# A change to a kernel

A Trainium2 kernel in raw Bass. Each change is traced through the code before it is run; then its result is given, and at the end why.

## The inputs

From the reference program:

~~~python
kernel_name = 'mk_macaron_d1_jaxref_r4_a1d12e'
_drawn_inputs = setup_inputs
def setup_inputs(seed: int=0):
    np.random.seed(seed)
    _w = jnp.asarray
    def _L0_attn_setup():
        import jax, jax.numpy as jnp
        import numpy as np
        D_MODEL = 512
        key = jax.random.key(seed)
        kx, kw, kb = jax.random.split(key, 3)
        B, T, D = (4, 1024, D_MODEL)
        x = jax.random.normal(kx, (B, T, D), dtype=jnp.float32)
        scale = 1.0 / np.sqrt(D)
        W = jax.random.uniform(kw, (D, 3 * D), dtype=jnp.float32, minval=-scale, maxval=scale)
        b = jax.random.uniform(kb, (3 * D,), dtype=jnp.float32, minval=-scale, maxval=scale)
        return {'x': x, 'W': W, 'b': b}
    _L0_attn_in = _L0_attn_setup()
    def _L0_ffn_setup():
        import jax, jax.numpy as jnp
        import numpy as np
        EPS = 1e-06
        Q_B = 128.0
        def layer_norm(x):
            mean = jnp.mean(x, axis=-1, keepdims=True)
            var = jnp.var(x, axis=-1, keepdims=True)
            return (x - mean) / jnp.sqrt(var + EPS)
        def absmax_quant(x):
            gamma = jnp.max(jnp.abs(x), axis=-1, keepdims=True)
            x_hat = jnp.clip(x * Q_B / gamma, -Q_B + EPS, Q_B - EPS)
            return x_hat * gamma / Q_B
        def ternarize_weights(w):
            gamma = jnp.mean(jnp.abs(w))
            return jnp.sign(jnp.round(w / (gamma + EPS))) * gamma
        def bitlinear(x, w):
            xn = layer_norm(x)
            x_hat = xn + jax.lax.stop_gradient(absmax_quant(xn) - xn)
            w_hat = w + jax.lax.stop_gradient(ternarize_weights(w) - w)
            return jnp.einsum('bsd,od->bso', x_hat, w_hat)
        key = jax.random.key(seed)
        k1, k2, k3 = jax.random.split(key, 3)
        B, S, D = (4, 512, 512)
        x = jax.random.normal(k1, (B, S, D), dtype=jnp.float32)
        w_fc = jax.random.normal(k2, (4 * D, D), dtype=jnp.float32) / np.sqrt(D)
        w_proj = jax.random.normal(k3, (D, 4 * D), dtype=jnp.float32) / np.sqrt(4 * D)
        return {'x': x, 'w_fc': w_fc, 'w_proj': w_proj}
    _L0_ffn_in = _L0_ffn_setup()
    _d = {'L0_attn_x': _L0_attn_in['x'], 'L0_attn_W': _L0_attn_in['W'], 'L0_attn_b': _L0_attn_in['b'], 'L0_ffn_w_fc': _L0_ffn_in['w_fc'], 'L0_ffn_w_proj': _L0_ffn_in['w_proj']}
    _x0 = _d['L0_attn_x']
    _d['L0_attn_x'] = jax.random.normal(jax.random.fold_in(jax.random.key(seed), 1), (2, 2048, 512), dtype=_x0.dtype)
    del _x0
    return _d
def setup_inputs(seed=0):
    import zlib
    import numpy as np
    out = dict(_drawn_inputs(seed))
    spreads = {}
    factors = {'L0_attn_b': 8.0}
    for name, (base, spread) in spreads.items():
        noise = np.random.default_rng([zlib.crc32(name.encode()), seed]).standard_normal(out[name].shape)
        drawn = base * np.exp(spread * noise) if base else spread * noise
        out[name] = jnp.asarray(drawn.astype(out[name].dtype))
    for name, factor in factors.items():
        out[name] = (out[name] * factor).astype(out[name].dtype)
    return out
~~~

## The kernel

This version passes the check below. Parts that the changes do not touch are left out, as marked.

~~~python
from contextlib import ExitStack
import concourse.bass as bass
from concourse import mybir
F32 = mybir.dt.float32
F16 = mybir.dt.float16
ALU = mybir.AluOpType
ACT = mybir.ActivationFunctionType
AX = mybir.AxisListType
P = 128
EPS_LN = 1e-5
EPS_BIT = 1e-6
XS = 2048.0
US = 1024.0
GS = 2.0 ** -5
TS = GS * US
def wait(eng, sem, value):
    if isinstance(value, int) and value <= 0:
        return
    eng.wait_ge(sem, value)
def macaron_kernel(nc, x, WT, W, b, wfT, wpT, out):
    NB, T, D = x.shape
    F = wfT.shape[1]
    DC = D // P
    FB = F // P
    SUB = 4
    TOK = SUB * P
    NT = NB * T // TOK
    TPB = T // TOK
    LAG = 4
    STEPS = FB
    NS = NT * SUB
# ... lines 32 to 38 left out
    with ExitStack() as ctx:
        def sb(name, shape, dt=F32):
            return ctx.enter_context(nc.sbuf_tensor(name, shape, dt))
        def sem(name):
            return ctx.enter_context(nc.semaphore(name))
        X = sb("X", [P, NS, D])
# ... lines 45 to 47 left out
        qT = sb("qT", [P, 2, 2, DC, P], F16)
        G2 = sb("G2", [P, LAG, 2, TOK], F16)
        U = sb("U", [P, 2, 2, DC, D], F16)
        Gacc = sb("Gacc", [P, DC, D])
# ... lines 52 to 61 left out
        scratch = sb("scratch", [P, 10240])
        def region(a, n, dt=F32):
            r = scratch[:, a:a + n]
            return r.bitcast(dt) if dt != F32 else r
        hl = region(0, 2048, F16).rearrange("p (h s d) -> p h s d", h=2, s=SUB)
        hlA = region(2048, 2048, F16).rearrange("p (h s d) -> p h s d", h=2, s=SUB)
        hlQ = region(4096, 2048, F16).rearrange("p (h s d) -> p h s d", h=2, s=SUB)
        gf = region(6144, 1024).rearrange("p (r t) -> p r t", r=2)
        sq = region(7168, 1024).rearrange("p (r t) -> p r t", r=2)
        vb = region(8192, 1024).rearrange("p (r t) -> p r t", r=2)
        ub = region(9216, 1024).rearrange("p (r t) -> p r t", r=2)
        sums = G2[:].rearrange("p a h t -> p (a h t)").bitcast(F32).rearrange("p (r t) -> p r t", r=4)
        Wst = [region(a, 1536).rearrange("p (j d) -> p j d", j=3) for a in (2048, 0)]
        GH = region(6144, 2048, F16).rearrange("p (h c d) -> p h c d", h=2, c=DC)
        term = [region(a, 512) for a in (3584, 1536, 9216)]
        wf_st = X[:, 4 * SUB:8 * SUB, :].rearrange("p (c s) d -> p c (s d)", c=DC)
        wp_st = [X[:, 2 * SUB:4 * SUB, :], region(2048, 4096).rearrange("p (c d) -> p c d", d=D)]
        WT_st = X[:, 4 * SUB:6 * SUB, :]
        W_st = X[:, 6 * SUB:8 * SUB, :].rearrange("p (c j) d -> p c j d", c=DC)
        def small(name, *shape):
            return sb(name, [P, *shape])
        st = small("st", SUB, 6)
# ... lines 84 to 96 left out
        mu = small("mu", DC)
        bcol = small("bcol", 12)
        acol, babs, ra, bn, raS = (small(n, 8) for n in ("acol", "babs", "ra", "bn", "raS"))
        red = small("red", 24)
# ... lines 101 to 103 left out
        def bank(name):
            return ctx.enter_context(nc.psum_tensor(name, [P, 512], F32))
        H = [bank("H0"), bank("H1")]
        A = [bank(f"A{s}") for s in range(SUB)]
        S = [bank("S0"), bank("S1")]
        QB = S + H
# ... lines 110 to 113 left out
        s_wst = [sem("Wchunk_loaded0"), sem("Wchunk_loaded1")]
# ... lines 115 to 122 left out
        ub_chain, ub_diag, ub_row, ub_prod, ub_hi, ub_lo = (
            sem(n) for n in ("u_chain", "u_diag", "u_row", "u_prod", "u_hi", "u_lo"))
        ln_stat, ln_aggr, ln_pre, ln_pow, ln_r, ln_v, ln_hi, ln_lo = (
            {k: sem(f"{n}{k}") for k in "FAQ"} for n in
            ("ln_stat", "ln_aggr", "ln_pre", "ln_pow", "ln_r", "ln_v", "ln_hi", "ln_lo"))
        ln_mean = {k: sem(f"ln_mean{k}") for k in "FA"}
        t_ready, t_saved = sem("t_ready"), sem("t_saved")
        h_ready, gelu_done, sq_done, hi_done, lo_done, acc_done, acc_one, proj_done = (
            sem(n) for n in ("h_ready", "gelu_done", "sq_done", "hi_done", "lo_done", "acc_done",
                             "acc_one", "proj_done"))
        stat_ready, post_step, post_pre, post_pow, p_sub, x_pre, x_sub = (
            sem(n) for n in ("stat_ready", "post_step", "post_pre", "post_pow", "p_sub", "x_pre", "x_sub"))
        gram_ready, gram_saved = sem("gram_ready"), sem("gram_saved")
        mu_saved = sem("mu_saved")
        qt_ready, qt_saved, q_ready, q_mul, q_add, q_saved = (
            sem(n) for n in ("qt_ready", "qt_saved", "q_ready", "q_mul", "q_add", "q_saved"))
        g_hi, g_lo, g_zero, gt_ready, gt_saved = (sem(n) for n in ("g_hi", "g_lo", "g_zero", "gt_ready", "gt_saved"))
        gu_ready, gu_saved, qd, red_ready, red_chain, s_pow, s_diag, s_row, s_saved = (
            sem(n) for n in ("gu_ready", "gu_saved", "quad_chain", "red_ready", "red_chain",
                             "s_pow", "s_diag", "s_row", "s_saved"))
        mw_ready = sem("mu_W_ready")
        qt, red_saved = sem("quad_term"), sem("red_saved")
        thr_p, sc_chain, sc_one = sem("thr_p"), sem("sc_chain"), sem("sc_one")
        POST = 9
        QN = 1 + 3 * (DC - 1)
        RC = 15
        block = ctx.enter_context(nc.Block())
        @block.sync
        def _(sp):
            sp.dma_start(X[:, 0:SUB, :], x_v[:, 0:SUB, :]).then_inc(s_x[0], 16)
            for c in range(DC):
                sp.dma_start(wf_st[:, c, :], wf_v[:, c, :]).then_inc(s_wf[c], 16)
            for c in range(4):
                sp.dma_start(wp_st[c // 2][:, 4 * (c % 2):4 * (c % 2) + 4, :],
                             wp_v[:, 4 * c:4 * c + 4, :]).then_inc(s_wp[c], 16)
            with nc.allow_non_contiguous_dma(reason="the bias, one element per partition"):
                sp.dma_start(bcol[:], b_v).then_inc(s_b, 16)
            sp.dma_start(X[:, SUB:2 * SUB, :], x_v[:, SUB:2 * SUB, :]).then_inc(s_x[1], 16)
            sp.wait_ge(tern_f, 4)
            sp.dma_start(WT_st, WT_v[:, 0:8, :]).then_inc(s_WT, 16)
            sp.dma_start(W_st, W_v[:, :, 0:2 * D].rearrange("p c (j d) -> p c j d", j=2)).then_inc(s_W, 16)
            sp.wait_ge(tern_p, 4)
            for t in (2, 3):
                sp.dma_start(X[:, t * SUB:(t + 1) * SUB, :],
                             x_v[:, t * SUB:(t + 1) * SUB, :]).then_inc(s_x[t], 16)
            sp.wait_ge(ub_prod, 8)
            for t in range(4, NT):
                sp.dma_start(X[:, t * SUB:(t + 1) * SUB, :],
                             x_v[:, t * SUB:(t + 1) * SUB, :]).then_inc(s_x[t], 16)
            for o in range(NB):
                for c in range(DC):
                    if c == 0:
                        sp.wait_ge(gram_ready, DC * TPB * (o + 1))
                    if c == 1:
                        sp.wait_ge(t_ready, SUB * (TPB * (o + 1) + 2))
                    if c >= 2:
                        sp.wait_ge(gu_saved, 2 * (DC * o + c - 1))
                        sp.wait_ge(mw_ready, DC * o + c - 1)
                    sp.dma_start(Wst[c % 2], W_v[:, DC - 1 - c, :].rearrange("p (j d) -> p j d", j=3)
                                 ).then_inc(s_wst[c % 2], 16)
            with sp.Fori(0, NT - 1) as m:
                sp.wait_ge(x_sub, SUB * (m + NT + 1))
                sp.dma_start(out_v[:, bass.ts(m, SUB), :], X[:, bass.ts(m, SUB), :]).then_inc(out_stored, 16)
            for s in range(SUB):
                r = (NT - 1) * SUB + s
                sp.wait_ge(x_sub, SUB * (2 * NT - 1) + s + 1)
                sp.dma_start(out_v[:, r, :], X[:, r, :]).then_inc(out_stored, 16)
            sp.wait_ge(out_stored, 16 * (NT - 1 + SUB))
        @block.gpsimd
        def _(pool):
            nc.gpsimd.memset(half[:], -0.5).then_inc(const_ready, 1)
            nc.gpsimd.memset(ones32[:], 1.0).then_inc(const_ready, 1)
            nc.gpsimd.memset(ones16[:], 1.0).then_inc(const_ready, 1)
            nc.gpsimd.memset(id32[:], 0.0).then_inc(const_ready, 1)
            nc.gpsimd.memset(id16[:], 0.0).then_inc(const_ready, 1)
            pool.wait_ge(const_ready, 5)
            for m in (id32, id16):
                nc.gpsimd.affine_select(out=m[:], in_=m[:], compare_op=ALU.not_equal, fill=1.0, base=0,
                                        pattern=[[-1, P]], channel_multiplier=1).then_inc(const_ready, 1)
            def rsqrt(dst, src, pre, done, k, per=1):
                pool.wait_ge(pre, per * (k + 1))
                nc.gpsimd.tensor_tensor(dst[:], src[:], half[:], ALU.pow).then_inc(done, 1)
            def tile(n, gram, nxt):
                if gram:
                    rsqrt(pwA, veA, ln_pre["A"], ln_pow["A"], n - 1)
                if nxt:
                    rsqrt(pw, ve, ln_pre["F"], ln_pow["F"], n + 1)
                rsqrt(pwP, veP, post_pre, post_pow, n)
            rsqrt(pw, ve, ln_pre["F"], ln_pow["F"], 0)
            tile(0, False, True)
            with pool.Fori(1, TPB + 1) as n:
                tile(n, True, True)
            rsqrt(ip, prod, red_chain, s_pow, 0, RC)
            with pool.Fori(TPB + 1, NT - 1) as n:
                tile(n, True, True)
            with pool.Fori(NT - 1, NT + 1) as n:
                tile(n, True, True)
            rsqrt(ip, prod, red_chain, s_pow, 1, RC)
            with pool.Fori(NT + 1, NT + 3) as n:
                tile(n, False, True)
            with pool.Fori(NT + 3, 2 * NT - 1) as n:
                tile(n, False, True)
            tile(2 * NT - 1, False, False)
        @block.tensor
        def _(pe):
            def transposes(i, k, src, sm_lo, dst_bank, done, chunk=0):
                ps = dst_bank[:].bitcast(F16).rearrange("p (h c t) -> p h c t", h=2, c=DC)
                pe.wait_ge(sm_lo, SUB * k + i + 1)
                for h in range(2):
                    for c in range(DC):
                        last = nc.tensor.transpose(ps[:, h, c, :], src[:, h, i, c * P:(c + 1) * P], id16[:])
                last.then_inc(done, 1)
            def fc(n, b):
                B = FB * n + b
                wait(pe, gelu_done, B - 1)
                for c in range(DC):
                    for h in range(2):
                        last = nc.tensor.matmul(H[b % 2][:], wf[:, c, b * P:(b + 1) * P], xT[:, h, c, :],
                                                start=(c == 0 and h == 0), stop=(c == DC - 1 and h == 1))
                last.then_inc(h_ready, 1)
            def proj(n, b):
                pe.wait_ge(lo_done, FB * n + b + 1)
                if b == 0:
                    wait(pe, x_sub, SUB * n)
                for s in range(SUB):
                    for h in range(2):
                        last = nc.tensor.matmul(A[s][:], G2[:, b % LAG, h, s * P:(s + 1) * P], wp[:, b, :],
                                                start=(b == 0 and h == 0), stop=(b == FB - 1 and h == 1))
                    if b == FB - 1:
                        last.then_inc(p_sub, 1)
                if b < FB - 1:
                    last.then_inc(proj_done, 1)
            def gram(n, m):
                if m == 0:
                    pe.wait_ge(ln_lo["A"], SUB * n)
                if m < 2 and n_has_q[0]:
                    pe.wait_ge(q_mul, SUB * (n - (NT - 1)) + 3 + m)
# ... lines 260 to 276 left out
            def q_transpose(n, s):
                m = n - (NT - 1)
                if s >= 2:
                    pe.wait_ge(q_mul, SUB * m + s - 1)
                transposes(s, m, hlQ, ln_lo["Q"], S[s % 2], qt_ready)
            def q_product(n, s):
                m = n - (NT - 1)
                pe.wait_ge(qt_saved, SUB * m + s + 1)
                for c in range(DC):
                    for i, (l, r) in enumerate(((0, 0), (0, 1), (1, 0))):
                        last = nc.tensor.matmul(S[s % 2][:], qT[:, s % 2, l, c, :], U[:, 0, r, c, :],
                                                start=(c == 0 and i == 0), stop=(c == DC - 1 and i == 2))
                last.then_inc(q_ready, 1)
            n_has_q = [False]
            def tile(n, with_gram, with_q, nxt, hooks=None):
                n_has_q[0] = with_q
                if with_q:
                    pe.wait_ge(post_step, POST * (n - 1) + 4)
                    q_transpose(n, 0)
                    pe.wait_ge(t_saved, SUB * n + 2)
                    q_transpose(n, 1)
                for b in range(LAG):
                    if b == 0:
                        pe.wait_ge(t_saved, SUB * (n + 1))
                    if hooks:
                        hooks(b)
                    fc(n, b)
                    if with_q and b in (1, 2):
                        q_product(n, b - 1)
                for b in range(LAG, STEPS):
                    if hooks:
                        hooks(b)
                    fc(n, b)
                    if hooks and (b - LAG) % 4 == 0:
                        pe.wait_ge(tern_p, (b - LAG) // 4 + 1)
                    proj(n, b - LAG)
                    if with_q:
                        if b in (5, 6):
                            q_transpose(n, b - 3)
                        if b in (7, 8):
                            q_product(n, b - 5)
                    if with_gram and 10 <= b < 14:
                        gram(n, b - 10)
                for i in range(SUB):
                    if hooks and i == 0:
                        pe.wait_ge(tern_p, 4)
                    if i == 3:
                        stats(n, nxt)
                    proj(n, FB - LAG + i)
                    if nxt and i < 2:
                        if i == 0:
                            if with_gram:
                                pe.wait_ge(gram_saved, DC * n)
                            if with_q:
                                pe.wait_ge(q_mul, SUB * (n - (NT - 2)))
                            if hooks:
                                pe.wait_ge(tsum_saved, 1)
                        else:
                            pe.wait_ge(gelu_done, FB * (n + 1))
                        for j in (2 * i, 2 * i + 1):
                            transposes(j, n + 1, hl, ln_lo["F"], QB[j], t_ready)
            def stats(n, nxt):
                pe.wait_ge(acc_done, FB * (n + 1))
                if nxt:
                    pe.wait_ge(t_saved, SUB * (n + 1) + 1)
                for j, a in enumerate((acc1, acc2)):
                    for s in range(SUB):
                        last = nc.tensor.matmul(S[0][:, SUB * j + s:SUB * j + s + 1], a[:, s * P:(s + 1) * P],
                                                ones32[:, 0:1], start=True, stop=True)
                last.then_inc(stat_ready, 1)
            def quad(o, n):
                pe.wait_ge(g_lo, DC * (o + 1))
                pe.wait_ge(t_saved, SUB * (n + 2))
                pe.wait_ge(post_step, POST * n + 4)
                for h in range(2):
                    ps = S[h][:].bitcast(F16)
                    k = 0
                    for i in range(DC - 1):
                        for j in range(i + 1, DC):
                            last = nc.tensor.transpose(ps[:, k * P:(k + 1) * P], GH[:, h, i, j * P:(j + 1) * P],
                                                       id16[:])
                            k += 1
                    last.then_inc(gt_ready, 1)
                for g in range(DC):
                    m = DC - 1 - g
                    if g == 1:
                        pe.wait_ge(gt_saved, 2 * (o + 1))
                    for j, r in ((1, 0), (0, 1)):
                        r += 2 if g % 2 == 0 else 0
                        if g >= 2:
                            pe.wait_ge(gu_saved, 2 * (DC * o + g - 2) + r % 2 + 1)
                        for c in reversed(range(DC)) if g else range(DC):
                            first_c = DC - 1 if g else 0
                            last_c = DC - 1 - first_c
                            for i, (l, h) in enumerate(((0, 0), (0, 1), (1, 0))):
                                last = nc.tensor.matmul(QB[r][:], GH[:, l, c, m * P:(m + 1) * P], U[:, j, h, c, :],
                                                        start=(c == first_c and i == 0),
                                                        stop=(c == last_c and i == 2))
                        last.then_inc(gu_ready, 1)
                    if g:
                        mu_w(o, g - 1, n)
                mu_w(o, DC - 1, n)
                pe.wait_ge(qd, QN * (o + 1))
                for r in range(3):
                    a = sums[:, r, :]
                    for c in range(DC):
                        last = nc.tensor.matmul(S[0][:, DC * r + c:DC * r + c + 1], a[:, c * P:(c + 1) * P],
                                                ones32[:, 0:1], start=True, stop=True)
                last.then_inc(red_ready, 1)
                pe.wait_ge(red_saved, 2 * (o + 1))
            def mu_w(o, g, n):
                m = DC - 1 - g
                if g == 0:
                    pe.wait_ge(x_sub, SUB * n + 1)
                pe.wait_ge(s_wst[g % 2], 16 * (2 * o + g // 2 + 1))
                for i, j in enumerate((1, 2, 0)):
                    for c in range(DC):
                        r = (g * 3 + i) * DC + c
                        last = nc.tensor.matmul(A[0][:, r:r + 1], Wst[g % 2][:, j, c * P:(c + 1) * P],
                                                mu[:, m:m + 1], start=True, stop=True)
                last.then_inc(mw_ready, 1)
            def rows(o, n):
                pe.wait_ge(t_saved, SUB * (n + 2))
                pe.wait_ge(post_step, POST * n + 4)
                for j in range(2):
                    pe.wait_ge(s_diag, 2 * o + j + 1)
                    for c in range(DC):
                        last = nc.tensor.matmul(S[j][:, c * P:(c + 1) * P], ones32[:], diag[:, j, c, :],
                                                start=True, stop=True)
                    last.then_inc(s_row, 1)
                pe.wait_ge(s_saved, 2 * (o + 1))
            pe.wait_ge(const_ready, 7)
            for i in range(SUB):
                transposes(i, 0, hl, ln_lo["F"], QB[i], t_ready)
            pe.wait_ge(abs_dve, 2)
            pe.wait_ge(abs_act, 2)
            nc.tensor.matmul(A[1][:, 0:4], ones32[:], absum[:, 0, :], start=True, stop=True
                             ).then_inc(total_ready, 1)
            def first(b):
# ... lines 416 to 454 left out
        def _(act):
            def ln_wait(kind, k, half, before=None):
                if half:
                    act.wait_ge(ln_lo[kind], SUB * k + 2)
                else:
                    if kind == "F":
                        act.wait_ge(ln_r["F"], 4 * (k + 1))
                    elif kind == "A":
                        act.wait_ge(ln_r["A"], 2 * (k + 1))
                    if before:
                        act.wait_ge(*before)
            def ln_rows(kind, k, t, dst, half):
                buf = ub if kind == "Q" else vb
                for s in (2 * half, 2 * half + 1):
                    if kind == "F":
                        nb, r = nbF[:, s:s + 1], rf[:, s:s + 1]
                    else:
                        nb, r = nbA[:, bass.ds(SUB * t + s, 1)], rA[:, bass.ds(SUB * t + s, 1)]
                    nc.scalar.activation(buf[:, s % 2, :], X[:, SUB * t + s, :], ACT.Identity, bias=nb, scale=r
                                         ).then_inc(ln_v[kind], 1)
                for s in (2 * half, 2 * half + 1):
                    act.wait_ge(ln_v[kind], SUB * k + s + 1)
                    nc.scalar.activation(dst[:, 0, s, :], buf[:, s % 2, :], ACT.Copy).then_inc(ln_hi[kind], 1)
            def save_transposed(i, k, dst, ready, done):
                act.wait_ge(ready, SUB * k + i + 1)
                nc.scalar.activation(dst, QB[i][:].bitcast(F16).rearrange("p (h c t) -> p h c t", h=2, c=DC),
                                     ACT.Copy).then_inc(done, 1)
            def save_q(m, s):
                act.wait_ge(qt_ready, SUB * m + s + 1)
                if s >= 2:
                    act.wait_ge(q_ready, SUB * m + s - 1)
                nc.scalar.activation(qT[:, s % 2], S[s % 2][:].bitcast(F16).rearrange(
                    "p (h c t) -> p h c t", h=2, c=DC), ACT.Copy).then_inc(qt_saved, 1)
            def gelu(n, b):
                B = FB * n + b
                act.wait_ge(h_ready, B + 1)
                wait(act, acc_done, B - 1)
                nc.scalar.activation(gf[:, b % 2, :], H[b % 2][:], ACT.Gelu, scale=hscale[:, 0:1]
                                     ).then_inc(gelu_done, 1)
            def split(n, b, rows):
                B = FB * n + b
# ... lines 496 to 507 left out
            def tile(n, with_gram, with_q, nxt, hooks=None, next_q=True):
                m = n - (NT - 1)
                t = n + 1 - NT if with_q else n + 1
                for b in range(STEPS + 1):
                    if with_q and b == 0:
                        save_q(m, 0)
                        save_q(m, 1)
                    if b < STEPS:
                        gelu(n, b)
                    rows = []
                    if with_q and next_q and b in (10, 12):
                        rows = ["Q", m + 1, m + 1, hlQ, (b - 10) // 2, (q_saved, SUB * (m + 1))]
                    if with_gram and b in (4, 6):
                        rows = ["A", n - 1, n - 1, hlA, (b - 4) // 2, (ln_lo["F"], SUB * (n + 1))]
                    if nxt and b in (11, 13):
                        rows = ["F", n + 1, t, hl, (b - 11) // 2,
                                (ln_lo["A"], SUB * n) if with_gram else (ln_lo["F"], SUB * (n + 1))]
                    if b:
                        split(n, b - 1, rows)
                    if rows:
                        ln_rows(*rows[:-1])
                    if hooks:
                        hooks(b)
                    if with_q:
                        if b in (6, 7):
                            save_q(m, b - 4)
                if nxt:
                    for i in range(SUB):
                        if i == 0:
                            act.wait_ge(h_ready, FB * (n + 1))
                        save_transposed(i, n + 1, xT[:, :, :, i * P:(i + 1) * P], t_ready, t_saved)
# ... lines 539 to 557 left out
            def first(b):
                if 9 <= b < 13:
                    for i in (2 * (b - 9), 2 * (b - 9) + 1):
                        act.wait_ge(ub_prod, i + 1)
                        nc.scalar.activation(U[:, i // 4, 0, i % 4, :], ub[:, i % 2, :], ACT.Copy
                                             ).then_inc(ub_hi, 1)
            act.wait_ge(s_x[1], 16)
            tile(0, False, False, True, first)
            for t in range(2, NT):
                act.wait_ge(s_x[t], 16)
            with act.Fori(1, TPB + 1) as n:
                tile(n, True, False, True)
            def quad(o):
                act.wait_ge(gt_ready, 2 * o + 1)
                k = 0
                for i in range(DC - 1):
                    w = DC - 1 - i
                    last = nc.scalar.activation(
                        GH[:, 0, i + 1:DC, i * P:(i + 1) * P],
                        S[0][:].bitcast(F16)[:, k * P:(k + w) * P].rearrange("p (c d) -> p c d", c=w), ACT.Copy)
                    k += w
                last.then_inc(gt_saved, 1)
            quad(0)
            with act.Fori(TPB + 1, NT - 1) as n:
                tile(n, True, False, True)
            for j in range(2):
                ln_wait("Q", 0, j)
                ln_rows("Q", 0, 0, hlQ, j)
            with act.Fori(NT - 1, NT + 1) as n:
                tile(n, True, True, True)
            quad(1)
            with act.Fori(NT + 1, NT + 3) as n:
                tile(n, False, True, True)
# ... lines 591 to 595 left out
        def _(dve):
            V = nc.vector
            def ln_stats(kind, k, s, row):
                V.bn_stats((st if kind == "F" else stA)[:, s, :], X[:, row, :]).then_inc(ln_stat[kind], 1)
            def ln_var(kind, k, t):
                stats = st if kind == "F" else stA
# ... lines 602 to 615 left out
                    V.tensor_scalar(veA[:], vtot[:], 1.0 / D, EPS_LN, ALU.mult, ALU.add).then_inc(ln_pre["A"], 1)
# ... lines 617 to 623 left out
                    V.tensor_scalar(rA[:, bass.ts(t, SUB)], pwA[:], XS, None, ALU.mult).then_inc(ln_r["A"], 1)
# ... lines 625 to 630 left out
                    V.tensor_tensor(zz[:], rz[:], vtot[:], ALU.mult).then_inc(ln_r["F"], 1)
                    dve.wait_ge(ln_r["F"], 4 * k + 2)
                    dve.wait_ge(ln_pow["F"], k + 1)
                    V.scalar_tensor_tensor(rf[:], pw[:], XS, zz[:], ALU.mult, ALU.mult).then_inc(ln_r["F"], 1)
                    dve.wait_ge(ln_r["F"], 4 * k + 3)
                    dve.wait_ge(ln_mean["F"], k + 1)
                    V.scalar_tensor_tensor(nbF[:], mF[:], -1.0, rf[:], ALU.mult, ALU.mult).then_inc(ln_r["F"], 1)
            def ln_low(kind, k, s, dst):
                buf = ub if kind == "Q" else vb
                dve.wait_ge(ln_hi[kind], SUB * k + s + 1)
                dve.wait_ge(ln_v[kind], SUB * k + s + 1)
                V.tensor_tensor(dst[:, 1, s, :], buf[:, s % 2, :], dst[:, 0, s, :], ALU.subtract
                                ).then_inc(ln_lo[kind], 1)
            def ln_lows(kind, k, half, dst):
                ln_low(kind, k, 2 * half, dst)
                ln_low(kind, k, 2 * half + 1, dst)
            def hidden(n, b):
                B = FB * n + b
# ... lines 649 to 693 left out
            def post_product(n, t, pair):
                for s in (2 * pair, 2 * pair + 1):
                    row = SUB * t + s
                    dve.wait_ge(x_pre, SUB * n + s + 1)
                    dve.wait_ge(p_sub, SUB * n + s + 1)
                    V.scalar_tensor_tensor(X[:, row, :], A[s][:], cP[:, s:s + 1], X[:, row, :],
                                           ALU.mult, ALU.add).then_inc(x_sub, 1)
            def gram_add(n, m):
                dve.wait_ge(gram_ready, DC * (n - 1) + m + 1)
                w = D - m * P
                if m == DC - 1:
                    V.scalar_tensor_tensor(mu[:], S[m % 2][:, 256:256 + DC], TS / XS, mu[:],
                                           ALU.mult, ALU.add).then_inc(mu_saved, 1)
                V.scalar_tensor_tensor(Gacc[:, m, m * P:D], S[m % 2][:, 0:w], GS / XS / XS, Gacc[:, m, m * P:D],
                                       ALU.mult, ALU.add).then_inc(gram_saved, 1)
            def q_add_rows(n, s):
                m = n - (NT - 1)
                row = SUB * m + s
                k = SUB * m + s
                dve.wait_ge(q_ready, k + 1)
                if s >= 2:
                    dve.wait_ge(q_saved, k - 1)
                V.tensor_tensor(ub[:, s % 2, :], S[s % 2][:], Srow[:], ALU.mult).then_inc(q_mul, 1)
                V.tensor_tensor(X[:, row, :], X[:, row, :], Brow[:], ALU.add).then_inc(q_add, 1)
                dve.wait_ge(q_mul, k + 1)
                dve.wait_ge(q_add, k + 1)
                V.tensor_tensor(X[:, row, :], X[:, row, :], ub[:, s % 2, :], ALU.add).then_inc(q_saved, 1)
            def tile(n, with_gram, with_q, nxt, hooks=None, next_q=True, post=True):
                m = n - (NT - 1)
                t = n + 1 - NT if with_q else n + 1
                t_last = n - 1 if with_gram else n - 1 - NT
                if post:
                    post_rows(n - 1, t_last)
                for b in range(STEPS):
                    if with_gram and b < 2:
                        dve.wait_ge(x_sub, SUB * (n - 1) + 2 * (b + 1))
                    if with_q and b in (5, 9):
                        dve.wait_ge(q_saved, SUB * m + (2 if b == 5 else 4))
                    if nxt and b == 10:
                        ln_scale("F", n + 1, t)
                    hidden(n, b)
                    if post and b == 0:
                        post_product(n - 1, t_last, 1)
                    if hooks:
                        hooks(b)
                    if with_q:
                        if next_q and b in (10, 12):
                            ln_lows("Q", m + 1, (b - 10) // 2, hlQ)
                        if b in (2, 3, 7, 8):
                            q_add_rows(n, (2, 3, 7, 8).index(b))
                    if with_gram:
                        if b < 2:
                            for s in (2 * b, 2 * b + 1):
                                ln_stats("A", n - 1, s, SUB * (n - 1) + s)
                        if b == 1:
                            ln_var("A", n - 1, n - 1)
                        if b == 2:
                            ln_scale("A", n - 1, n - 1)
                        if b in (4, 6):
                            ln_lows("A", n - 1, (b - 4) // 2, hlA)
                        if 10 <= b < 14:
                            gram_add(n, b - 10)
                    if nxt:
                        s01, s23 = (5, 9) if with_q else (7, 8)
                        if b in (s01, s23):
                            for s in ((0, 1) if b == s01 else (2, 3)):
                                ln_stats("F", n + 1, s, SUB * t + s)
                        if b == s23:
                            ln_var("F", n + 1, t)
                        if b in (11, 13):
                            ln_lows("F", n + 1, (b - 11) // 2, hl)
                post_scalars(n)
            V.memset(Gacc[:], 0.0).then_inc(g_zero, 1)
            V.memset(mu[:], 0.0).then_inc(g_zero, 1)
            dve.wait_ge(s_x[0], 16)
            for s in range(SUB):
# ... lines 770 to 778 left out
            def thresholds(j, total):
                dve.wait_ge(total_ready, j + 1)
                V.tensor_reduce(gam[:, j:j + 1], total, AX.X, ALU.add).then_inc(scal, 1)
                dve.wait_ge(scal, 1 if j == 0 else 7)
                V.tensor_scalar(gam[:, j:j + 1], gam[:, j:j + 1], 1.0 / (D * F), None, ALU.mult).then_inc(scal, 1)
                dve.wait_ge(scal, 2 if j == 0 else 8)
                V.tensor_scalar(theta[:, j, 0:1], gam[:, j:j + 1], EPS_BIT, 0.5, ALU.add, ALU.mult
                                ).then_inc(neg_ready, 1)
                V.tensor_scalar(theta[:, j, 1:2], gam[:, j:j + 1], EPS_BIT, -0.5, ALU.add, ALU.mult
                                ).then_inc(neg_ready, 1)
                dve.wait_ge(neg_ready, 2 * (j + 1))
            def ternary(j, i, src, dst, below, done):
                V.tensor_scalar(below, src, theta[:, j, 1:2], None, ALU.is_lt).then_inc(done[0], 1)
                dve.wait_ge(done[0], i + 1)
                V.scalar_tensor_tensor(dst, src, theta[:, j, 0:1], below, ALU.is_gt, ALU.subtract
                                       ).then_inc(done[1], 1)
# ... lines 795 to 816 left out
            def first(b):
                if b == 0:
                    dve.wait_ge(total_ready, 2)
                    V.tensor_reduce(gam[:, 1:2], A[0][:, 0:4], AX.X, ALU.add).then_inc(scal, 1)
                    dve.wait_ge(scal, 7)
                    V.tensor_scalar(gam[:, 1:2], gam[:, 1:2], 1.0 / (D * F), None, ALU.mult).then_inc(scal, 1)
# ... lines 823 to 870 left out
            def first_all(b):
                first_low(b)
                first(b)
                if b == 12:
                    dve.wait_ge(tsum_ready, 1)
                    V.tensor_copy(Tsum[:], S[1][:]).then_inc(tsum_saved, 1)
            def first_low(b):
                if 8 <= b < 12:
                    for i in (2 * (b - 8), 2 * (b - 8) + 1):
                        dve.wait_ge(ub_hi, i + 1)
                        V.tensor_tensor(U[:, i // 4, 1, i % 4, :], ub[:, i % 2, :], U[:, i // 4, 0, i % 4, :],
                                        ALU.subtract).then_inc(ub_lo, 1)
            dve.wait_ge(s_x[1], 16)
            tile(0, False, False, True, first_all, post=False)
            for t in range(2, NT):
                dve.wait_ge(s_x[t], 16)
            dve.wait_ge(g_zero, 2)
            dve.wait_ge(tsum_saved, 1)
            with dve.Fori(1, TPB + 1) as n:
                tile(n, True, False, True)
            def quad(o, n):
                dve.wait_ge(gram_saved, DC * TPB * (o + 1))
                for m in range(DC):
                    V.tensor_copy(GH[:, 0, m, m * P:D], Gacc[:, m, m * P:D]).then_inc(g_hi, 1)
                for m in range(DC):
                    dve.wait_ge(g_hi, DC * o + m + 1)
                    V.tensor_tensor(GH[:, 1, m, m * P:D], Gacc[:, m, m * P:D], GH[:, 0, m, m * P:D],
                                    ALU.subtract).then_inc(g_lo, 1)
                dve.wait_ge(gt_ready, 2 * (o + 1))
                k = 0
                for i in range(DC - 1):
                    w = DC - 1 - i
                    last = V.tensor_copy(GH[:, 1, i + 1:DC, i * P:(i + 1) * P],
                                         S[1][:].bitcast(F16)[:, k * P:(k + w) * P].rearrange("p (c d) -> p c d", c=w))
                    k += w
                last.then_inc(gt_saved, 1)
                post_rows(n, n % NT)
                post_product(n, n % NT, 1)
                for g in range(DC):
                    m = DC - 1 - g
                    r = 2 if g % 2 == 0 else 0
                    dve.wait_ge(s_wst[g % 2], 16 * (2 * o + g // 2 + 1))
                    wq_, wk_, wv_ = (Wst[g % 2][:, j, :] for j in range(3))
                    dve.wait_ge(gu_ready, 2 * (DC * o + g) + 1)
                    if g == 0:
                        V.tensor_tensor(sums[:, 0, :], QB[r][:], wk_, ALU.mult).then_inc(qd, 1)
                        V.tensor_tensor(sums[:, 1, :], QB[r][:], wv_, ALU.mult).then_inc(gu_saved, 1)
                        dve.wait_ge(gu_ready, 2 * (DC * o + g) + 2)
                        V.tensor_tensor(sums[:, 2, :], QB[r + 1][:], wq_, ALU.mult).then_inc(gu_saved, 1)
                    else:
                        dve.wait_ge(qd, QN * o + 3 * g - 2)
                        V.tensor_tensor(term[0], QB[r][:], wk_, ALU.mult).then_inc(qt, 1)
                        V.tensor_tensor(term[1], QB[r][:], wv_, ALU.mult).then_inc(gu_saved, 1)
                        dve.wait_ge(qt, (DC - 1) * o + g)
                        V.tensor_tensor(sums[:, 0, :], sums[:, 0, :], term[0], ALU.add).then_inc(qd, 1)
                        dve.wait_ge(gu_ready, 2 * (DC * o + g) + 2)
                        V.tensor_tensor(term[2], QB[r + 1][:], wq_, ALU.mult).then_inc(gu_saved, 1)
                        dve.wait_ge(gu_saved, 2 * (DC * o + g) + 1)
                        V.tensor_tensor(sums[:, 1, :], sums[:, 1, :], term[1], ALU.add).then_inc(qd, 1)
                        dve.wait_ge(gu_saved, 2 * (DC * o + g) + 2)
                        V.tensor_tensor(sums[:, 2, :], sums[:, 2, :], term[2], ALU.add).then_inc(qd, 1)
                dve.wait_ge(red_ready, o + 1)
                V.tensor_copy(red[:, 0:3 * DC], S[0][:, 0:3 * DC]).then_inc(red_saved, 1)
                V.tensor_reduce(red[:, 3 * DC:6 * DC].rearrange("p (r a) -> p r a", a=1),
                                A[0][:, 0:3 * DC * DC].rearrange("p (g r) -> p r g", g=DC), AX.X, ALU.add
                                ).then_inc(red_saved, 1)
                V.memset(Gacc[:], 0.0).then_inc(g_zero, 1)
                V.memset(mu[:], 0.0).then_inc(g_zero, 1)
                dve.wait_ge(g_zero, 2 * (o + 2))
            def quad_scale(o):
                def chain(ins):
                    c0[0] += 1
                    ins.then_inc(red_chain, 1)
                    dve.wait_ge(red_chain, c0[0])
                def chain_v(ins):
                    c1[0] += 1
                    ins.then_inc(sc_chain, 1)
                    dve.wait_ge(sc_chain, c1[0])
                c0, c1 = [RC * o], [5 * o]
                dve.wait_ge(red_saved, 2 * (o + 1))
                kk_, kv_, qq_, mk, mv, mq = (red[:, DC * i:DC * (i + 1)] for i in range(6))
                bq, bk, bv = (bcol[:, DC * i:DC * (i + 1)] for i in range(3))
                n_q, n_k = bn[:, 0:DC], bn[:, DC:2 * DC]
                r_q, r_k = ra[:, 0:DC], ra[:, DC:2 * DC]
                chain(V.tensor_tensor(mk, mk, r_k, ALU.mult))
                chain(V.scalar_tensor_tensor(k1[:], n_k, float(T * TS), mk, ALU.mult, ALU.add))
                chain(V.tensor_tensor(mq, mq, r_q, ALU.mult))
                chain(V.scalar_tensor_tensor(q1[:], n_q, float(T * TS), mq, ALU.mult, ALU.add))
                chain(V.tensor_tensor(kk[:], bk, mk, ALU.mult))
                chain(V.tensor_tensor(kk[:], kk[:], kk_, ALU.add))
                chain(V.tensor_tensor(qq[:], bq, mq, ALU.mult))
                chain(V.tensor_tensor(qq[:], qq[:], qq_, ALU.add))
                chain(V.tensor_tensor(k2[:], bk, k1[:], ALU.mult))
                chain(V.tensor_tensor(kk[:], kk[:], k2[:], ALU.add))
                chain(V.tensor_tensor(q2[:], bq, q1[:], ALU.mult))
                chain(V.tensor_tensor(qq[:], qq[:], q2[:], ALU.add))
                chain(V.tensor_tensor(kk[:], kk[:], r_k, ALU.mult))
                chain(V.tensor_tensor(qq[:], qq[:], r_q, ALU.mult))
                chain(V.tensor_tensor(prod[:], kk[:], qq[:], ALU.mult))
                chain_v(V.tensor_tensor(kv[:], bv, k1[:], ALU.mult))
                chain_v(V.tensor_tensor(kv[:], kv[:], kv_, ALU.add))
                chain_v(V.tensor_tensor(k2[:], n_k, mv, ALU.mult))
                chain_v(V.tensor_tensor(kv[:], kv[:], k2[:], ALU.add))
                dve.wait_ge(s_pow, o + 1)
                chain_v(V.tensor_tensor(sc2[:], kv[:], ip[:], ALU.mult))
                V.tensor_scalar(scol[:], sc2[:], 1.0 / (XS * US), None, ALU.mult).then_inc(sc_one, 1)
                V.tensor_tensor(bsc[:], sc2[:], n_q, ALU.mult).then_inc(sc_one, 1)
                dve.wait_ge(sc_one, 2 * (o + 1))
                for j, col in ((0, scol), (1, bsc)):
                    for c in range(DC):
                        last = V.tensor_scalar(diag[:, j, c, :], id32[:], col[:, c:c + 1], None, ALU.mult)
                    last.then_inc(s_diag, 1)
            def quad_rows(o):
                for j, row in ((0, Srow), (1, Brow)):
                    dve.wait_ge(s_row, 2 * o + j + 1)
                    V.tensor_copy(row[:], S[j][:]).then_inc(s_saved, 1)
                dve.wait_ge(s_saved, 2 * (o + 1))
# ... lines 988 to 1008 left out
def kernel(L0_attn_x, L0_attn_W, L0_attn_b, L0_ffn_w_fc, L0_ffn_w_proj):
# ... lines 1010 to 1021 left out
    args = [nc.dram_tensor(n, a.shape, F32, kind="ExternalInput").ap() for n, a in arrays.items()]
    out = nc.dram_tensor("out", arrays["x"].shape, F32, kind="ExternalOutput").ap()
# ... lines 1024 to 1026 left out
~~~

## The check

Each version is built for the chip and then run in the instruction-level simulator with its race detector on. The run must end, and the outputs must be finite and agree with the reference within bounds. A version can fail by a data race, a semaphore race, a deadlock, NaN or inf, wrong values, a read of memory that it has not written, or a refusal by the build. The simulator fills memory that was never written with NaN and refuses most reads of bytes that still belong to an earlier tile. The race detector takes semaphore waits and drains, with what follows from them, as order. Queue order serves between TensorE's matmuls and transposes, except in the row-tile case below; on another engine it does not order a compute instruction's write after an earlier compute instruction's read, whatever the distance. It also counts as data races, when nothing orders them, two engines on one PSUM bank and 32-partition quadrant, reads included; two matmuls from different row tiles of one tiling mode into one bank and quadrant; and two Pool instructions in which different Q7 cores both read or both write the same 16 partitions, the cores being counted from each operand's start partition. A wait on an engine's compute instruction covers its earlier compute instructions. Most reads of SBUF or PSUM bytes last written under another tensor's name are refused, padding included.

## Change 1, to the kernel above

~~~diff
--- before.py
+++ after.py
@@ -71,6 +71,10 @@
         vb = region(8192, 1024).rearrange("p (r t) -> p r t", r=2)
         ub = region(9216, 1024).rearrange("p (r t) -> p r t", r=2)
         sums = G2[:].rearrange("p a h t -> p (a h t)").bitcast(F32).rearrange("p (r t) -> p r t", r=4)
+        more = region(8192, 1024).rearrange("p (r t) -> p r t", r=2)
+        mu_sum = [sums[:, 3, :], more[:, 0, :], more[:, 1, :]]
+        qT32 = qT[:].rearrange("p a h c t -> p (a h c t)").bitcast(F32)
+        mu_term = [qT32[:, 0:512], qT32[:, 512:1024], region(9728, 512)]
         Wst = [region(a, 1536).rearrange("p (j d) -> p j d", j=3) for a in (2048, 0)]
         GH = region(6144, 2048, F16).rearrange("p (h c d) -> p h c d", h=2, c=DC)
         term = [region(a, 512) for a in (3584, 1536, 9216)]
@@ -140,7 +144,7 @@
         gu_ready, gu_saved, qd, red_ready, red_chain, s_pow, s_diag, s_row, s_saved = (
             sem(n) for n in ("gu_ready", "gu_saved", "quad_chain", "red_ready", "red_chain",
                              "s_pow", "s_diag", "s_row", "s_saved"))
-        mw_ready = sem("mu_W_ready")
+        mw_prod, mw_ready = sem("mu_W_product"), sem("mu_W_sum")
         qt, red_saved = sem("quad_term"), sem("red_saved")
         thr_p, sc_chain, sc_one = sem("thr_p"), sem("sc_chain"), sem("sc_one")
         POST = 9
@@ -177,7 +181,7 @@
                         sp.wait_ge(t_ready, SUB * (TPB * (o + 1) + 2))
                     if c >= 2:
                         sp.wait_ge(gu_saved, 2 * (DC * o + c - 1))
-                        sp.wait_ge(mw_ready, DC * o + c - 1)
+                        sp.wait_ge(mw_prod, 3 * (DC * o + c - 1))
                     sp.dma_start(Wst[c % 2], W_v[:, DC - 1 - c, :].rearrange("p (j d) -> p j d", j=3)
                                  ).then_inc(s_wst[c % 2], 16)
             with sp.Fori(0, NT - 1) as m:
@@ -208,15 +212,24 @@
                 if nxt:
                     rsqrt(pw, ve, ln_pre["F"], ln_pow["F"], n + 1)
                 rsqrt(pwP, veP, post_pre, post_pow, n)
+            def quad(o):
+                for g in range(1, DC):
+                    for i in range(3):
+                        pool.wait_ge(mw_prod, 3 * (DC * o + g) + i + 1)
+                        if g > 1:
+                            pool.wait_ge(mw_ready, 3 * ((DC - 1) * o + g - 2) + i + 1)
+                        nc.gpsimd.tensor_tensor(mu_sum[i], mu_sum[i], mu_term[i], ALU.add).then_inc(mw_ready, 1)
             rsqrt(pw, ve, ln_pre["F"], ln_pow["F"], 0)
             tile(0, False, True)
             with pool.Fori(1, TPB + 1) as n:
                 tile(n, True, True)
+            quad(0)
             rsqrt(ip, prod, red_chain, s_pow, 0, RC)
             with pool.Fori(TPB + 1, NT - 1) as n:
                 tile(n, True, True)
             with pool.Fori(NT - 1, NT + 1) as n:
                 tile(n, True, True)
+            quad(1)
             rsqrt(ip, prod, red_chain, s_pow, 1, RC)
             with pool.Fori(NT + 1, NT + 3) as n:
                 tile(n, False, True)
@@ -373,28 +386,17 @@
                                                         start=(c == first_c and i == 0),
                                                         stop=(c == last_c and i == 2))
                         last.then_inc(gu_ready, 1)
-                    if g:
-                        mu_w(o, g - 1, n)
-                mu_w(o, DC - 1, n)
-                pe.wait_ge(qd, QN * (o + 1))
-                for r in range(3):
-                    a = sums[:, r, :]
+                for r in (3, 4, 5, 0, 1, 2):
+                    if r == 3:
+                        pe.wait_ge(mw_ready, 3 * (DC - 1) * (o + 1))
+                    if r == 0:
+                        pe.wait_ge(qd, QN * (o + 1))
+                    a = sums[:, r, :] if r < 4 else more[:, r - 4, :]
                     for c in range(DC):
                         last = nc.tensor.matmul(S[0][:, DC * r + c:DC * r + c + 1], a[:, c * P:(c + 1) * P],
                                                 ones32[:, 0:1], start=True, stop=True)
                 last.then_inc(red_ready, 1)
-                pe.wait_ge(red_saved, 2 * (o + 1))
-            def mu_w(o, g, n):
-                m = DC - 1 - g
-                if g == 0:
-                    pe.wait_ge(x_sub, SUB * n + 1)
-                pe.wait_ge(s_wst[g % 2], 16 * (2 * o + g // 2 + 1))
-                for i, j in enumerate((1, 2, 0)):
-                    for c in range(DC):
-                        r = (g * 3 + i) * DC + c
-                        last = nc.tensor.matmul(A[0][:, r:r + 1], Wst[g % 2][:, j, c * P:(c + 1) * P],
-                                                mu[:, m:m + 1], start=True, stop=True)
-                last.then_inc(mw_ready, 1)
+                pe.wait_ge(red_saved, o + 1)
             def rows(o, n):
                 pe.wait_ge(t_saved, SUB * (n + 2))
                 pe.wait_ge(post_step, POST * n + 4)
@@ -577,6 +579,17 @@
                         S[0][:].bitcast(F16)[:, k * P:(k + w) * P].rearrange("p (c d) -> p c d", c=w), ACT.Copy)
                     k += w
                 last.then_inc(gt_saved, 1)
+                for g in range(DC):
+                    m = DC - 1 - g
+                    if g == 0:
+                        act.wait_ge(mu_saved, TPB * (o + 1))
+                        act.wait_ge(ln_lo["F"], SUB * (TPB * (o + 1) + 2))
+                    act.wait_ge(s_wst[g % 2], 16 * (2 * o + g // 2 + 1))
+                    for i, j in enumerate((1, 2, 0)):
+                        if g > 1:
+                            act.wait_ge(mw_ready, 3 * ((DC - 1) * o + g - 2) + i + 1)
+                        nc.scalar.activation((mu_sum if g == 0 else mu_term)[i], Wst[g % 2][:, j, :], ACT.Copy,
+                                             scale=mu[:, m:m + 1]).then_inc(mw_prod, 1)
             quad(0)
             with act.Fori(TPB + 1, NT - 1) as n:
                 tile(n, True, False, True)
@@ -929,14 +942,12 @@
                         V.tensor_tensor(sums[:, 1, :], sums[:, 1, :], term[1], ALU.add).then_inc(qd, 1)
                         dve.wait_ge(gu_saved, 2 * (DC * o + g) + 2)
                         V.tensor_tensor(sums[:, 2, :], sums[:, 2, :], term[2], ALU.add).then_inc(qd, 1)
+                dve.wait_ge(mw_ready, 3 * (DC - 1) * (o + 1))
+                V.memset(mu[:], 0.0).then_inc(g_zero, 1)
+                V.memset(Gacc[:], 0.0).then_inc(g_zero, 1)
+                dve.wait_ge(g_zero, 2 * (o + 2))
                 dve.wait_ge(red_ready, o + 1)
-                V.tensor_copy(red[:, 0:3 * DC], S[0][:, 0:3 * DC]).then_inc(red_saved, 1)
-                V.tensor_reduce(red[:, 3 * DC:6 * DC].rearrange("p (r a) -> p r a", a=1),
-                                A[0][:, 0:3 * DC * DC].rearrange("p (g r) -> p r g", g=DC), AX.X, ALU.add
-                                ).then_inc(red_saved, 1)
-                V.memset(Gacc[:], 0.0).then_inc(g_zero, 1)
-                V.memset(mu[:], 0.0).then_inc(g_zero, 1)
-                dve.wait_ge(g_zero, 2 * (o + 2))
+                V.tensor_copy(red[:], S[0][:, 0:6 * DC]).then_inc(red_saved, 1)
             def quad_scale(o):
                 def chain(ins):
                     c0[0] += 1
@@ -947,7 +958,7 @@
                     ins.then_inc(sc_chain, 1)
                     dve.wait_ge(sc_chain, c1[0])
                 c0, c1 = [RC * o], [5 * o]
-                dve.wait_ge(red_saved, 2 * (o + 1))
+                dve.wait_ge(red_saved, o + 1)
                 kk_, kv_, qq_, mk, mv, mq = (red[:, DC * i:DC * (i + 1)] for i in range(6))
                 bq, bk, bv = (bcol[:, DC * i:DC * (i + 1)] for i in range(3))
                 n_q, n_k = bn[:, 0:DC], bn[:, DC:2 * DC]
~~~

### Trace

1. Hunks in order.
 - Views: `more` = scratch 8192..9216 (the `vb` bytes); `mu_sum` = `sums[:, 3]` plus two rows of `more`; `mu_term` = two halves of `qT` as F32 plus scratch 9728..10240 (`ub` row 1).
 - Semaphores: `mw_prod` is new, and `mw_ready` now counts Pool sums.
 - Sync: the `Wst` reload waits on `mw_prod`.
 - Pool: new `quad(o)` with nine adds, called before the `s_pow` rsqrt.
 - PE: the `mu_w` matmuls into A[0] are gone; the final column sums run r = 3, 4, 5, 0, 1, 2 into S[0][:, 0:24], and `red_saved` counts to o+1.
 - ACT: twelve `Wst * mu` products per quad.
 - DVE: waits on `mw_ready`, memsets moved before `red_ready`, one copy of 24 columns.
 - `quad_scale`: waits `red_saved` o+1.

2. Sizes. With NB=2, T=2048: TPB=4, NT=8, DC=4. G2 holds 4·2·512 F16 = 2048 F32, so `sums` has four rows and row 3 is slot 3. qT holds 2·2·4·128 = 2048 F16 = 1024 F32, so both halves fit. GH ends at 8192, `more` ends at 9216, `term[2]` takes 9216..9728 and `mu_term[2]` takes 9728..10240. Nothing overlaps within the quad.

3. Counts. `mw_prod` rises 3 per g, 12 per o. Pool waits `3*(DC*o+g)+i+1`: at o=0, g=1, i=0 that is 4, and at o=1, g=3, i=2 it is 24, the full total. `mw_ready` rises 9 per o; the g=2 wait is i+1 and the g=3 wait is 3+i+1, each naming the previous add of that row. `mu_saved` rises once per gram tile (m=3), reaching 4 after n=4 and 8 after n=8, as `TPB*(o+1)` asks. `ln_lo["F"]` wait is 24 at o=0: tile 4 finishes set 5, giving 24. At o=1 it is 40, and tile 8 finishes set 9, giving 40. The counts agree.

4. Is G2 slot 3 free when ACT writes `mu_sum[0]`? The last reader is `proj(4, 15)`, issued after the last `t_ready`. ACT's quad first does `act.wait_ge(gt_ready, 2*o+1)`, and those PE transposes follow proj 15 on the tensor queue. The Trainium skill (TensorE page) says matmuls complete in program order, so this wait covers the reads.

5. `vb` and `ub` row 1 before ACT writes them. DVE's last readers are `ln_low("F", ...)` at b=11, 13 and, in tile 8, the Q lows at b=10, 12. The `ln_lo["F"]` wait reaches the b=13 instruction and covers the earlier DVE ones, `q_add_rows` included. qT in quad(1): `q_product(8, 3)` precedes tile 8's `t_ready`, which ACT waited on in `save_transposed`. These entries are ordered.

6. Reuse afterwards. `Wst` reload at c=2 needs `gu_saved` 2 and `mw_prod` 3, so both DVE and ACT have finished with g=0; c=3 needs 4 and 6. `mu_term` rewritten at g=2 waits for Pool's g=1 add of the same i, and g=3 waits for g=2. After the quad, ACT's next writes to qT, `vb`, G2 and `ub` follow PE signals issued after PE's own `mw_ready` wait and column sums. DVE's mu memset follows `mw_ready` 9(o+1), which implies every ACT read of mu. Each reuse is covered.

7. Operand legality: Pool adds use SBUF only. ACT takes a [P,1] F32 `scale` from `mu` and writes F32 to SBUF. PE reads F32 rows with ones32. Nothing is refused here.

8. Removed waits on PE. The old text had `pe.wait_ge(qd, QN*(o+1))` before any write to S[0]. The new loop is
 `for r in (3, 4, 5, 0, 1, 2):` with `if r == 3: pe.wait_ge(mw_ready, 3*(DC-1)*(o+1))` and only `if r == 0: pe.wait_ge(qd, ...)`.
 So r = 3, 4, 5 write S[0][:, 12:24] after `mw_ready` alone. Who still uses S[0] then? QB = S + H, so QB[0] is S[0]. At g=3 (odd), j=1 goes to r=0, which is S[0]. DVE reads it with `V.tensor_tensor(term[0], QB[r][:], wk_, ...)` and `V.tensor_tensor(term[1], QB[r][:], wv_, ...)`, after `gu_ready` 7 at o=0.

9. Does `mw_ready` = 9 imply those two reads? Following it back at o=0: Pool's g=3 adds need `mw_prod` 10..12 and its own g=2 adds. ACT's g=3 products need `mw_ready` 4..6 minus the earlier row steps, and `s_wst[1]` = 32. That load needs Sync's `gu_saved` ≥ 2·(3−1) = 4 and `mw_prod` ≥ 6. `gu_saved` 4 is DVE's g=1 step. Nothing in the chain reaches DVE's g=3 step, or even g=2. PE's own waits at g=3 are `gu_saved` 2·1+1 = 3 and 4, again g=1. Pool's preceding rsqrt work waits on post scalars, which DVE issues before the g loop.

10. So PE's matmul to S[0] column 12 and DVE's full-bank read of S[0] for g=3 have no order. They overlap in bytes 12..23 of the row on all partitions, and share bank and quadrants. The PSUM page of the Trainium skill says a TensorE write beside a VectorE read in one bank and quadrant is a collision. The later `qd` wait before r=0 comes after the offending writes. If Pool and ACT happen to be slow the values survive, but the detector counts missing order, not timing.

11. Deadlock test: DVE waits `mw_ready`, then `red_ready`. PE needs `mw_ready` and `qd` 10(o+1), the latter being issued earlier by DVE. Pool and ACT need nothing from DVE's tail. No cycle appears. `g_zero` reaches 2(o+2) with the memsets swapped, and both are awaited together.

12. Left-out lines (`post_rows`, `split`, `hidden` and others) do not sit between PE's g=3 matmuls and its r=3 writes, so they cannot supply the order. Weighing: counts, views and reuse hold; the early writes of S[0] at r = 3..5 against DVE's g=3 reads are unordered on every schedule, first in quad 0. The forecast is a data race on PSUM bank S[0].

Verdict before the run: it fails with a data race (chance of passing: 5 in 100).

### Result

The version failed with a data race.

~~~text
PsumBankConflict: PSUM bank conflict (core 0): PE WRITE(S0) and the earlier DVE READ(S0) both use PSUM bank 6, partitions 0-31, and nothing orders them: the earlier instruction is DVE instruction #626 and engine PE is only synchronized with DVE instructions through #616.
Prior Instruction I-7121 : DVE TensorTensor out=[dt.float32@scratch_set+1536:[[10240, 128], [1, 512]]] in=[dt.float32@S0_set:[[512, 128], [1, 512]], dt.float32@scratch_set+1024:[[10240, 128], [1, 512]]] op=AluOpType.mult  update:S[gu_saved]++1
Current Instruction I-1305 :  PE Matmult wait:S[mu_W_sum]>=9 out=[dt.float32@S0_set+12:[[512, 128], [1, 1]]] in=[dt.float32@ones32_set:[[128, 128], [1, 1]], dt.float32@G2_set+1536:[[2048, 128], [1, 128]]] start_tensor_calc=True stop_tensor_calc=True tile_size=(128, 128) tile_position=(0, 0) 
~~~

## Trying a fix

Steps 8 to 10 found this. The PE write at S0+12 waits only for mu_W_sum >= 9; DVE #626 is the g = 3 `term[1]` product, beyond #616. Its own `gu_saved` increment, number 8·o + 7, also covers `term[0]`, so PE can wait for that.

~~~diff
--- before.py
+++ after.py
@@ -390,4 +390,5 @@
                     if r == 3:
                         pe.wait_ge(mw_ready, 3 * (DC - 1) * (o + 1))
+                        pe.wait_ge(gu_saved, 2 * DC * (o + 1) - 1)
                     if r == 0:
                         pe.wait_ge(qd, QN * (o + 1))
~~~

Counts 7 and 15 name the last DVE reads of S[0] in each quad; the remaining product reads S[1]. DVE reaches them from `gu_ready`, which PE has already issued, so no cycle forms. The later `qd` wait still guards the first three sums. The remaining risk is a second fault among the reused views or the moved memsets, perhaps through a left-out line; the printed order appears to cover them. Chance of passing: 87 in 100.

The patched version passed the check.

The run confirms that `gu_saved` 8·o + 7 supplies the missing order; the patched version was not run on a chip. It cures the fault. The sums r = 3..5 now start only after DVE's first two g = 3 products, still before `qd`. `A[0]` with `mu_w`'s former `x_sub` wait could also hold them, if the copy into `red` then read both banks; that was not run. The forecast's "the last DVE reads of S[0] in each quad" is false: the copy into `red` reads it later.

## Why change 1 failed

The deciding rule, in the message and in the Trainium skill's PSUM page, is that two engines on one bank and quadrant need ordering. In the passing kernel `pe.wait_ge(qd, QN * (o + 1))`, 10 at o = 0, stood before all column sums; DVE's last `qd` increment in a quad comes after all its reads of the products. By that page a chip is harmed when the accesses overlap: `PSUM_COLLISION` and wrong reads. An early write would also replace columns before DVE reads them.

The trace in hindsight. Steps 8 to 10 decided it, and the message confirms bank, reader and wait. Step 8 has one false phrase: the old `qd` wait stood "before any write to S[0]". It stood before the column sums; the `quad` transposes and the g = 1 and g = 3 products write `S[0]` earlier. The finding is unaffected. Step 10's "bytes 12..23 of the row" is wrong in unit: they are F32 columns 12 to 23, which are bytes 48 to 95. The bank is the same, so the race stands. The patched version keeps the new views, Pool adds and ACT products, so the check's pass supports steps 2 to 7 and 11 on the simulator. Steps 4 and 5 lean partly on left-out lines for where PE calls `quad`. No second fault appeared.

To carry over. When PSUM writes are moved ahead of a wait, find each earlier access, read or write, that another engine makes to the same bank and quadrant, and check that the remaining waits, with what follows from them, reach it.
